# A change to a kernel

A Trainium2 kernel in Tile for eight cores. Each change is traced through the code before it is run; then its result is given, and at the end why.

## The inputs

From the reference program:

~~~python
kernel_name = 'mk_xattn_seq_d1_seqx_r2_6139e0'
~~~

The reference program's inputs, by name, type and shape, before any split over the cores:

~~~text
x: bfloat16 [4, 1024, 512]
ctx_1024: bfloat16 [4, 1024, 512]
L0_xattn_qkv_w: bfloat16 [1536, 512]
L0_xattn_sa_out_w: bfloat16 [512, 512]
L0_xattn_sa_out_b: bfloat16 [512]
L0_xattn_r_w1: bfloat16 [128, 512]
L0_xattn_r_b1: bfloat16 [128]
L0_xattn_r_w2: bfloat16 [1, 128]
L0_xattn_r_b2: bfloat16 [1]
L0_xattn_ca_in_w: bfloat16 [1536, 512]
L0_xattn_ca_in_b: bfloat16 [1536]
L0_xattn_ca_out_w: bfloat16 [512, 512]
L0_xattn_ca_out_b: bfloat16 [512]
L0_xattn_ff_w1: bfloat16 [2048, 512]
L0_xattn_ff_b1: bfloat16 [2048]
L0_xattn_ff_w2: bfloat16 [512, 2048]
L0_xattn_ff_b2: bfloat16 [512]
L0_xattn_n1_g: bfloat16 [512]
L0_xattn_n1_b: bfloat16 [512]
L0_xattn_n2_g: bfloat16 [512]
L0_xattn_n2_b: bfloat16 [512]
L0_xattn_n3_g: bfloat16 [512]
L0_xattn_n3_b: bfloat16 [512]
~~~

## The kernel

This version passes the check below.

~~~python
from contextlib import ExitStack
import concourse.bass as bass
import concourse.tile as tile
from concourse import mybir
from concourse.kernels.custom_comms.mesh import tile_mesh_allgather_device
F32 = mybir.dt.float32
BF = mybir.dt.bfloat16
ACTF = mybir.ActivationFunctionType
ALU = mybir.AluOpType
ENG = mybir.EngineType
EPS = 1e-5
P = "L0_xattn_"
def input_shard_spec():
    return {"ctx_1024": (("core_a", "core_b"), None, None)}
class Fillers:
    def __init__(self):
        self.gens = []
        self.tick = 0
    def add(self, gen, front=False):
        ent = [gen, 0]
        if front:
            ent.append(True)
            n = sum(1 for e in self.gens if len(e) > 2)
            self.gens.insert(n, ent)
        else:
            self.gens.append(ent)
        return ent
    def _step(self, ent):
        try:
            d = next(ent[0])
            ent[1] = self.tick + (d or 0)
            return True
        except StopIteration:
            self.gens.remove(ent)
            return False
    def pull(self, n=1):
        for _ in range(n):
            self.tick += 1
            for ent in list(self.gens):
                if ent[1] >= self.tick:
                    continue
                if self._step(ent):
                    break
    def ensure(self, ent):
        while ent in self.gens:
            self.tick += 1
            self._step(ent)
    def until(self, ent):
        while ent in self.gens:
            self.pull(1)
def kernel(tc, ins, outs):
    nc = tc.nc
    out = outs[0]
    x = ins["x"]
    ctx = ins["ctx_1024"]
    W = {k[len(P):]: v for k, v in ins.items() if k.startswith(P)}
    pid = nc.partition_id()
    bidx = pid // 2
    h = pid % 2
    with ExitStack() as es:
        cp = es.enter_context(tc.tile_pool(name="cp", bufs=1))
        wk = es.enter_context(tc.tile_pool(name="wk", bufs=3))
        scp = es.enter_context(tc.tile_pool(name="scp", bufs=3, space=bass.MemoryType.PSUM))
        mmp = es.enter_context(tc.tile_pool(name="mmp", bufs=2, space=bass.MemoryType.PSUM))
        def sc_tile(dt=F32):
            return scp.tile([128, 1024 if dt == F32 else 2048], dt, tag="sc", name="sc")
        def mm_tile(dt=F32):
            return mmp.tile([128, 512 if dt == F32 else 1024], dt, tag="mm", name="mm")
        es.enter_context(tc.manual_schedule(engines={ENG.PE, ENG.Activation, ENG.SP, ENG.DVE, ENG.Pool}))
        xall = wk.tile([128, 4, 2, 512], BF, name="xall", tag="big8", bufs=2)
        xv = x.rearrange("b (s j p) d -> b j p s d", j=2, p=128)
        def load_x(s0, s1):
            for j, hh in ((0, h), (1, 1 - h)):
                nc.sync.dma_start(out=xall[:, s0:s1, j, :],
                                  in_=xv[bass.ds(bidx, 1), bass.ds(hh, 1)][0, 0][:, s0:s1, :])
        def wT(name, rows, r0=0, tname=None):
            src = W[name]
            t = cp.tile([128, src.shape[1] // 128, rows], BF, name=tname or name)
            nc.sync.dma_start_transpose(out=t[:], in_=src[r0:r0 + rows, :])
            return t
        def load_rows(eng, names, tname):
            t = cp.tile([64, 128], BF, name=tname)
            o = 0
            for name, n in names:
                src = W[name] if name != "r_w2" else W[name][0]
                eng.dma_start(out=t[o:o + n, :], in_=src.rearrange("(c p) -> c p", p=128))
                col[name] = (o, n)
                o += n
            return t, o
        col = {}
        pro1, np1 = load_rows(nc.scalar, [("n1_g", 4), ("n1_b", 4)], "pro1")
        def brow(name, lo, n):
            t = cp.tile([128, n], BF, name=name + "_b%d" % lo)
            nc.sync.dma_start(out=t[:], in_=W[name][lo:lo + n].partition_broadcast(128))
            return t
        load_x(0, 1)
        wkT = wT("qkv_w", 512, 512, "wkT")
        wqT = wT("qkv_w", 512, 0, "wqT")
        wvT = wT("qkv_w", 512, 1024, "wvT")
        load_x(1, 2)
        x0 = wk.tile([128, 8, 512], BF, name="x0", tag="big8", bufs=2)
        x0v = x[0].rearrange("(t p) d -> p t d", p=128)
        for q in range(2):
            nc.sync.dma_start(out=x0[:, 4 * q:4 * q + 4, :], in_=x0v[:, 4 * q:4 * q + 4, :])
        load_x(2, 4)
        rw1T = wT("r_w1", 128)
        pro2, np2 = load_rows(nc.sync, [("r_b1", 1), ("r_w2", 1), ("n2_g", 4), ("n2_b", 4), ("n3_g", 4), ("n3_b", 4),
                                        ("ca_in_b", 12), ("ff_b1", 16)], "pro2")
        rb2b = cp.tile([128, 1], BF, name="rb2b")
        nc.sync.dma_start(out=rb2b[:], in_=W["r_b2"][0:1].partition_broadcast(128))
        ctxT = cp.tile([128, 4, 1024], BF, name="ctxT")
        nc.sync.dma_start_transpose(out=ctxT[:], in_=ctx[0])
        cvT = wT("ca_in_w", 512, 1024, "cvT")
        sob = brow("sa_out_b", 0, 512)
        soT = wT("sa_out_w", 512)
        cob = brow("ca_out_b", 0, 512)
        coT = wT("ca_out_w", 512)
        ckT = wT("ca_in_w", 512, 512, "ckT")
        cqT = wT("ca_in_w", 512, 0, "cqT")
        fb2 = brow("ff_b2", 0, 512)
        f1T = wT("ff_w1", 2048)
        f2T = wT("ff_w2", 512)
        ones = cp.tile([128, 512], BF, name="ones")
        nc.vector.memset(ones[:], 1.0)
        mhalf = cp.tile([128, 8], F32, name="mhalf")
        nc.vector.memset(mhalf[:], -0.5)
        hc = cp.tile([128, 2], F32, name="hc")
        nc.vector.memset(hc[:, 0:1], 0.0)
        nc.vector.memset(hc[:, 1:2], 1.0)
        ident = cp.tile([128, 128], BF, name="ident")
        nc.gpsimd.affine_select(out=ident[:], in_=ones[:, 0:128], pattern=[[1, 128]], compare_op=ALU.is_equal,
                                fill=0.0, base=0, channel_multiplier=-1)
        msk = cp.tile([128, 2, 128], BF, name="msk")
        nc.gpsimd.affine_select(out=msk[:, 0, :], in_=ones[:, 0:128], pattern=[[1, 128]], compare_op=ALU.is_ge,
                                fill=0.0, base=0, channel_multiplier=-1)
        ii = cp.tile([128, 4], F32, name="ii")
        nc.gpsimd.iota(ii[:], pattern=[[256, 4]], base=1, channel_multiplier=1, allow_small_or_imprecise_dtypes=True)
        hcol = cp.tile([128, 1], F32, name="hcol")
        nc.vector.tensor_copy(out=hcol[:], in_=hc[:, bass.ds(h, 1)])
        nc.vector.tensor_scalar(out=msk[:, 1, :], in0=ones[:, 0:128], scalar1=hcol[:], scalar2=None, op0=ALU.mult)
        rowinv = cp.tile([128, 4], F32, name="rowinv")
        nc.vector.scalar_tensor_tensor(out=rowinv[:], in0=hcol[:].to_broadcast([128, 4]), scalar=128.0, in1=ii[:],
                                       op0=ALU.mult, op1=ALU.add)
        nc.vector.reciprocal(out=rowinv[:], in_=rowinv[:])
        warm = sc_tile()
        for i in range(8):
            nc.tensor.matmul(warm[:, 0:512], lhsT=ones[:, 0:128], rhs=ones[:], start=True, stop=True)
        par = cp.tile([128, 64], F32, name="par")
        def params(pro, n, o):
            pp = mm_tile(BF)
            nc.tensor.transpose(pp[:, 0:n], pro[0:n, :], ident[0:n, 0:n])
            nc.vector.tensor_copy(out=par[:, o:o + n], in_=pp[:, 0:n])
        def pc(name, base=8):
            return par[:, base + col[name][0]:base + col[name][0] + col[name][1]]
        g1, b1n, rb1, rw2 = pc("n1_g", 0), pc("n1_b", 0), pc("r_b1"), pc("r_w2")
        g2, b2n, g3, b3n = pc("n2_g"), pc("n2_b"), pc("n3_g"), pc("n3_b")
        cibf, fb1 = pc("ca_in_b"), pc("ff_b1")
        def ln_stats(srcs, name):
            n = len(srcs)
            st = wk.tile([128, n, 6], F32, name="st" + name, tag="st%d" % n)
            mv = wk.tile([128, n, 2], F32, name="mv" + name, tag="mv%d" % n)
            for i, s in enumerate(srcs):
                nc.vector.bn_stats(out=st[:, i, :], in_=s)
            for i in range(n):
                nc.vector.bn_aggr(out=mv[:, i, :], in_=st[:, i, :])
            ve = wk.tile([128, n], F32, name="ve" + name, tag="ve%d" % n)
            nc.vector.tensor_scalar(out=ve[:], in0=mv[:, :, 1], scalar1=EPS, scalar2=None, op0=ALU.add)
            rs = wk.tile([128, n], F32, name="rs" + name, tag="rs%d" % n)
            nc.gpsimd.tensor_tensor(out=rs[:], in0=ve[:], in1=mhalf[:, 0:n], op=ALU.pow)
            return mv, rs
        def normalize(dst, src, mv, rs, i):
            nc.vector.tensor_scalar(out=dst, in0=src, scalar1=mv[:, i, 0:1], scalar2=rs[:, i:i + 1],
                                    op0=ALU.subtract, op1=ALU.mult)
        KT = cp.tile([128, 4, 8, 128], BF, name="KT")
        QT = cp.tile([128, 4, 4, 128], BF, name="QT")
        Va = cp.tile([128, 8, 16, 33], BF, name="Va")
        VM = cp.tile([128, 8, 528], BF, name="VM")
        KcT = cp.tile([128, 4, 1024], BF, name="KcT")
        QcT = cp.tile([128, 4, 4, 128], BF, name="QcT")
        Vc = cp.tile([128, 8, 16, 33], BF, name="Vc")
        res = cp.tile([128, 4, 512], F32, name="res")
        denall = cp.tile([128, 2, 4, 16], F32, name="denall")
        nc.gpsimd.memset(Va[:, :, :, 32:33], 1.0)
        def evac(eng, dst, src):
            if eng == 0:
                nc.vector.tensor_copy(out=dst, in_=src)
            else:
                nc.scalar.copy(out=dst, in_=src)
        xns = {}
        def g_ln1(s):
            mv, rs = ln_stats([xall[:, s, j, :] for j in range(2)], "l1%d" % s)
            yield 2
            if s % 2 == 0:
                xns[s // 2] = wk.tile([128, 2, 2, 512], BF, name="xn", tag="w4", bufs=2)
            xn = xns[s // 2]
            for j in range(2):
                normalize(xn[:, s % 2, j, :], xall[:, s, j, :], mv, rs, j)
            yield 1
        rst = {}
        def g_rstats():
            st = cp.tile([128, 4, 6], F32, name="rst")
            mv0 = cp.tile([128, 8, 2], F32, name="mv0")
            sq = cp.tile([128, 2, 4], F32, name="rsq")
            for i in range(4):
                junk = wk.tile([128, 512], BF, name="junk", tag="a1", bufs=5)
                nc.scalar.activation(out=junk[:], in_=x0[:, i, :], func=ACTF.Copy, accum_out=sq[:, 0, i:i + 1])
                junk2 = wk.tile([128, 512], BF, name="junk", tag="a1", bufs=5)
                nc.scalar.activation(out=junk2[:], in_=x0[:, i, :], func=ACTF.Square, accum_out=sq[:, 1, i:i + 1])
                nc.vector.bn_stats(out=st[:, i, :], in_=x0[:, 4 + i, :])
                nc.vector.bn_aggr(out=mv0[:, 4 + i, :], in_=st[:, i, :])
                yield 0
            nc.vector.tensor_scalar(out=sq[:], in0=sq[:], scalar1=1.0 / 512, scalar2=None, op0=ALU.mult)
            nc.vector.tensor_copy(out=mv0[:, 0:4, 0], in_=sq[:, 0, :])
            m2 = cp.tile([128, 4], F32, name="m2")
            nc.vector.tensor_tensor(out=m2[:], in0=sq[:, 0, :], in1=sq[:, 0, :], op=ALU.mult)
            nc.vector.tensor_tensor(out=mv0[:, 0:4, 1], in0=sq[:, 1, :], in1=m2[:], op=ALU.subtract)
            ve = cp.tile([128, 8], F32, name="ve0")
            nc.vector.tensor_scalar(out=ve[:], in0=mv0[:, :, 1], scalar1=EPS, scalar2=None, op0=ALU.add)
            rs0 = cp.tile([128, 8], F32, name="rs0")
            nc.gpsimd.tensor_tensor(out=rs0[:], in0=ve[:], in1=mhalf[:], op=ALU.pow)
            rst["mv"], rst["rs"] = mv0, rs0
            yield 2
        def g_proj(s, ps_of):
            xn = xns[s // 2][:, s % 2]
            xT = wk.tile([128, 4, 2, 128], BF, name="xT", tag="xT", bufs=2)
            pt = ps_of(BF)
            for dc in range(4):
                for j in range(2):
                    nc.tensor.transpose(pt[:, (dc * 2 + j) * 128:(dc * 2 + j + 1) * 128],
                                        xn[:, j, dc * 128:(dc + 1) * 128], ident[:])
            for dc in range(4):
                src = pt[:, dc * 256:(dc + 1) * 256].rearrange("p (a b) -> p a b", a=2)
                if dc % 2:
                    nc.scalar.activation(out=xT[:, dc], in_=src, func=ACTF.Identity, scale=g1[:, dc:dc + 1],
                                         bias=b1n[:, dc:dc + 1])
                else:
                    nc.vector.tensor_scalar(out=xT[:, dc], in0=src, scalar1=g1[:, dc:dc + 1],
                                            scalar2=b1n[:, dc:dc + 1], op0=ALU.mult, op1=ALU.add)
            yield 1
            for op in range(2):
                ps = ps_of()
                for o2 in range(2):
                    oc = 2 * op + o2
                    for dc in range(4):
                        nc.tensor.matmul(ps[:, o2 * 256:o2 * 256 + 256], lhsT=wkT[:, dc, oc * 128:(oc + 1) * 128],
                                         rhs=xT[:, dc], start=dc == 0, stop=dc == 3)
                dst = KT[:, 2 * op:2 * op + 2, 2 * s:2 * s + 2, :].rearrange("p a b c -> p a (b c)")
                src = ps[:, 0:512].rearrange("p (a b) -> p a b", a=2)
                evac(1 if op else 0, dst, src)
                yield 0
            ps = ps_of()
            for oc in range(4):
                for dc in range(4):
                    nc.tensor.matmul(ps[:, oc * 128:oc * 128 + 128], lhsT=wqT[:, dc, oc * 128:(oc + 1) * 128],
                                     rhs=xT[:, dc, 0, :], start=dc == 0, stop=dc == 3)
            nc.vector.tensor_copy(out=QT[:, :, s, :], in_=ps[:, 0:512].rearrange("p (a b) -> p a b", a=4))
            yield 0
            for j in range(2):
                pos = 2 * s + j
                ps = ps_of()
                for dc in range(4):
                    nc.tensor.matmul(ps[:, 0:512], lhsT=xT[:, dc, j, :], rhs=wvT[:, dc, :], start=dc == 0, stop=dc == 3)
                src = ps[:, 0:512].rearrange("p (a b) -> p a b", a=16)
                evac(1 - j, Va[:, pos, :, 0:32], src)
                yield 0
        kpos = cp.tile([128, 4, 2], F32, name="kpos")
        nkeep = cp.tile([128, 4], F32, name="nkeep")
        usc = cp.tile([128, 4], F32, name="usc")
        def hilo(src, n, name):
            t = cp.tile([128, n, 2, 16], BF, name="hl" + name)
            l = cp.tile([128, n, 16], F32, name="hll" + name)
            nc.vector.tensor_copy(out=t[:, :, 0, :], in_=src)
            nc.vector.tensor_tensor(out=l[:], in0=src, in1=t[:, :, 0, :], op=ALU.subtract)
            nc.vector.tensor_copy(out=t[:, :, 1, :], in_=l[:])
            return t
        def g_router():
            mv0, rs0 = rst["mv"], rst["rs"]
            params(pro2, np2, 8)
            rb2 = cp.tile([128, 1], F32, name="rb2")
            nc.vector.tensor_copy(out=rb2[:], in_=rb2b[:])
            rw = cp.tile([128, 2, 8], F32, name="rw")
            nc.vector.tensor_scalar(out=rw[:, 0, :], in0=rs0[:], scalar1=1.0 / 64, scalar2=None, op0=ALU.mult)
            nc.vector.scalar_tensor_tensor(out=rw[:, 1, :], in0=rw[:, 0, :], scalar=-1.0, in1=mv0[:, :, 0],
                                           op0=ALU.mult, op1=ALU.mult)
            wts = cp.tile([128, 2, 8, 4], BF, name="wts")
            nc.vector.memset(wts[:], 0.0)
            hi = cp.tile([128, 2, 8], BF, name="hi")
            lo = cp.tile([128, 2, 8], F32, name="lo")
            nc.vector.tensor_copy(out=hi[:], in_=rw[:])
            nc.vector.tensor_tensor(out=lo[:], in0=rw[:], in1=hi[:], op=ALU.subtract)
            for b in range(2):
                pr = slice(64 * b, 64 * b + 64)
                nc.vector.tensor_copy(out=wts[pr, :, :, b], in_=hi[pr])
                nc.vector.tensor_copy(out=wts[pr, :, :, 2 + b], in_=lo[pr])
            ps = mm_tile()
            v = ps[:, 0:128].rearrange("p (c t k) -> p c t k", c=4, t=8)
            first = True
            for dc in range(4):
                for t in range(8):
                    nc.tensor.matmul(v[:, dc, t, :], lhsT=x0[:, t, dc * 128:(dc + 1) * 128], rhs=wts[:, 0, t, :],
                                     start=first, stop=False, skip_group_check=True)
                    first = False
                nc.tensor.matmul(ps[:, dc * 32:dc * 32 + 32], lhsT=ones[:, 0:128],
                                 rhs=wts[:, 1].rearrange("p a b -> p (a b)"),
                                 start=False, stop=True, skip_group_check=True)
            xb = cp.tile([128, 4, 8, 4], F32, name="xb")
            nc.vector.tensor_copy(out=xb[:].rearrange("p a b c -> p (a b c)"), in_=ps[:, 0:128])
            xbs = cp.tile([128, 4, 8, 2], F32, name="xbs")
            nc.vector.tensor_tensor(out=xbs[:], in0=xb[:, :, :, 0:2], in1=xb[:, :, :, 2:4], op=ALU.add)
            xbf = xbs[:].rearrange("p a b c -> p a (b c)")
            nc.vector.tensor_tensor(out=xbf, in0=xbf, in1=g1.unsqueeze(2).to_broadcast([128, 4, 16]), op=ALU.mult)
            nc.vector.tensor_tensor(out=xbf, in0=xbf, in1=b1n.unsqueeze(2).to_broadcast([128, 4, 16]), op=ALU.add)
            xbh = hilo(xbf, 4, "x")
            yield 1
            ps = mm_tile()
            for oc in range(4):
                for dc in range(4):
                    nc.tensor.matmul(ps[:, oc * 32:oc * 32 + 32], lhsT=wkT[:, dc, oc * 128:(oc + 1) * 128],
                                     rhs=xbh[:, dc, :, :], start=dc == 0, stop=dc == 3)
            brs = cp.tile([128, 4, 2, 16], F32, name="brs")
            nc.vector.tensor_copy(out=brs[:].rearrange("p a b c -> p (a b c)"), in_=ps[:, 0:128])
            br = cp.tile([128, 4, 16], F32, name="br")
            nc.vector.tensor_tensor(out=br[:], in0=brs[:, :, 0, :], in1=brs[:, :, 1, :], op=ALU.add)
            brh = hilo(br[:], 4, "b")
            yield 1
            ps = mm_tile()
            for oc in range(4):
                nc.tensor.matmul(ps[:, 0:32], lhsT=rw1T[:, oc, :], rhs=brh[:, oc, :, :], start=oc == 0, stop=oc == 3)
            hds = cp.tile([128, 32], F32, name="hds")
            nc.vector.tensor_copy(out=hds[:], in_=ps[:, 0:32])
            hd = cp.tile([128, 1, 16], F32, name="hd")
            nc.vector.tensor_tensor(out=hd[:, 0, :], in0=hds[:, 0:16], in1=hds[:, 16:32], op=ALU.add)
            nc.vector.tensor_scalar(out=hd[:, 0, :], in0=hd[:, 0, :], scalar1=rb1, scalar2=0.0, op0=ALU.add, op1=ALU.max)
            nc.vector.tensor_scalar(out=hd[:, 0, :], in0=hd[:, 0, :], scalar1=rw2, scalar2=None, op0=ALU.mult)
            hdh = hilo(hd[:], 1, "h")
            yield 1
            ps = mm_tile()
            nc.tensor.matmul(ps[:, 0:32], lhsT=ones[:, 0:128], rhs=hdh[:, 0, :, :], start=True, stop=True)
            rsb = cp.tile([128, 32], F32, name="rsb")
            nc.vector.tensor_copy(out=rsb[:], in_=ps[:, 0:32])
            rr = cp.tile([128, 16], F32, name="rr")
            nc.vector.scalar_tensor_tensor(out=rr[:], in0=rsb[:, 0:16], scalar=rb2[:], in1=rsb[:, 16:32],
                                           op0=ALU.add, op1=ALU.add)
            nc.vector.tensor_scalar(out=rr[:], in0=rr[:], scalar1=0.0, scalar2=None, op0=ALU.is_gt)
            kt = cp.tile([128, 4, 2], F32, name="kt")
            for b in range(2):
                pr = slice(64 * b, 64 * b + 64)
                nc.vector.tensor_copy(out=kt[pr].rearrange("p a b -> p (a b)"),
                                      in_=rr[pr, :].rearrange("p (t b) -> p t b", b=2)[:, :, b])
            kd = cp.tile([128, 4], F32, name="kd")
            nc.vector.tensor_tensor(out=kd[:], in0=kt[:, :, 1], in1=kt[:, :, 0], op=ALU.subtract)
            nc.vector.tensor_scalar(out=kd[:], in0=kd[:], scalar1=hcol[:], scalar2=None, op0=ALU.mult)
            nc.vector.tensor_tensor(out=kpos[:, :, 0], in0=kt[:, :, 0], in1=kd[:], op=ALU.add)
            nc.vector.tensor_tensor(out=kpos[:, :, 1], in0=kt[:, :, 1], in1=kd[:], op=ALU.subtract)
            nc.vector.tensor_scalar(out=nkeep[:], in0=kpos[:, :, 0], scalar1=-1.0, scalar2=1.0, op0=ALU.mult, op1=ALU.add)
            nc.vector.tensor_tensor(out=usc[:], in0=nkeep[:], in1=rowinv[:], op=ALU.mult)
            yield 0
        VS = cp.tile([128, 3, 16, 32], BF, name="VS")
        VMh = {}
        def mask_V(s):
            for j in range(2):
                pos = 2 * s + j
                nc.vector.tensor_scalar(out=VM[:, pos, :], in0=Va[:, pos].rearrange("p a b -> p (a b)"),
                                        scalar1=kpos[:, s, j:j + 1], scalar2=None, op0=ALU.mult)
            t = wk.tile([128, 528], BF, name="VMh", tag="VMh", bufs=2)
            nc.vector.tensor_scalar(out=t[:], in0=VM[:, 2 * s + 1, :], scalar1=hcol[:], scalar2=None, op0=ALU.mult)
            VMh[s] = t
            nc.gpsimd.tensor_tensor(out=res[:, s, :], in0=xall[:, s, 0, :], in1=sob[:], op=ALU.add)
            if s < 3:
                nc.gpsimd.tensor_tensor(out=VS[:, s], in0=Va[:, 2 * s, :, 0:32], in1=Va[:, 2 * s + 1, :, 0:32], op=ALU.add)
                if s:
                    nc.gpsimd.tensor_tensor(out=VS[:, s], in0=VS[:, s], in1=VS[:, s - 1], op=ALU.add)
        def g_U(s):
            ps = mm_tile()
            nc.tensor.matmul(ps[:], lhsT=msk[:, 0, :], rhs=Va[:, 2 * s, :, 0:32], start=True, stop=False)
            if s:
                nc.tensor.matmul(ps[:], lhsT=ones[:, 0:128], rhs=VS[:, s - 1], start=False, stop=False)
            nc.tensor.matmul(ps[:], lhsT=msk[:, 1, :], rhs=Va[:, 2 * s + 1, :, 0:32], start=False, stop=True)
            U = wk.tile([128, 512], BF, name="U", tag="U", bufs=2)
            U_t[s] = U
            nc.vector.tensor_scalar(out=U[:], in0=ps[:], scalar1=usc[:, s:s + 1], scalar2=None, op0=ALU.mult)
            yield 0
        def g_crossK(oc):
            for half in range(2):
                ps = mm_tile()
                for dc in range(4):
                    nc.tensor.matmul(ps[:], lhsT=ckT[:, dc, oc * 128:(oc + 1) * 128],
                                     rhs=ctxT[:, dc, 512 * half:512 * half + 512], start=dc == 0, stop=dc == 3)
                dst, bk = KcT[:, oc, 512 * half:512 * half + 512], cibf[:, 4 + oc:5 + oc]
                if half:
                    nc.scalar.activation(out=dst, in_=ps[:], func=ACTF.Identity, bias=bk)
                else:
                    nc.vector.tensor_scalar(out=dst, in0=ps[:], scalar1=bk, scalar2=None, op0=ALU.add)
                yield 0
        cobv = cp.tile([128, 512], F32, name="cobv")
        def g_crossV():
            for k in range(8):
                ps = mm_tile()
                for dc in range(4):
                    nc.tensor.matmul(ps[:], lhsT=ctxT[:, dc, k * 128:(k + 1) * 128], rhs=cvT[:, dc, :],
                                     start=dc == 0, stop=dc == 3)
                evac(k % 2, Vc[:, k, :, 0:32], ps[:].rearrange("p (a b) -> p a b", a=16))
                yield 0
        def g_cobv():
            bvc = cp.tile([128, 4, 128], BF, name="bvc")
            nc.vector.tensor_copy(out=bvc[:], in_=cibf[:, 8:12].unsqueeze(2).to_broadcast([128, 4, 128]))
            ps = mm_tile()
            for t in range(4):
                nc.tensor.matmul(ps[:], lhsT=bvc[:, t, :], rhs=coT[:, t, :], start=t == 0, stop=t == 3)
            nc.vector.tensor_tensor(out=cobv[:], in0=ps[:], in1=cob[:], op=ALU.add)
            yield 0
        def batch(phase, s, t, poss):
            tiles = [sc_tile(), sc_tile()]
            dbl = phase == 0 and s == 0
            n = 4 if dbl else len(poss)
            for tt in range(2 if dbl else 1):
                for jj, pos in enumerate(poss):
                    for i in range(4):
                        pr = slice(32 * i, 32 * i + 32)
                        lhsT = KT[pr, t + tt, pos, :] if phase == 0 else KcT[pr, t, pos * 128:(pos + 1) * 128]
                        q = (QT if phase == 0 else QcT)[pr, t + tt, s, :]
                        o = (i % 2) * 512 + (2 * tt + jj) * 128
                        nc.tensor.matmul(tiles[i // 2][:, o:o + 128], lhsT=lhsT, rhs=q, start=True, stop=True,
                                         tile_position=(32 * i, 0), skip_group_check=True)
            sc = 512.0 ** -0.5 if phase == 0 else 32.0 ** -0.5
            pts = []
            for i in range(2):
                pt = wk.tile([128, 2, 4, 128], BF, name="pt", tag="pt", bufs=9)
                nc.scalar.activation(out=pt[:, :, 0:n, :].rearrange("p a b c -> p a (b c)"),
                                     in_=tiles[i][:].rearrange("p (a b) -> p a b", a=2)[:, :, 0:n * 128],
                                     func=ACTF.Exp, scale=sc)
                if phase == 0 and poss[-1] == 2 * s + 1:
                    for k in (0, 2) if dbl else (n - 2,):
                        w = pt[:, :, k, :]
                        nc.gpsimd.affine_select(out=w, in_=w, pattern=[[0, 2], [1, 128]], compare_op=ALU.is_ge,
                                                fill=0.0, base=0, channel_multiplier=-1)
                pts.append(pt)
            return poss, pts
        attn_t = {}
        U_t = {}
        def pv(phase, s, t, batches):
            off = 2 * (t % 2) if phase == 0 and s == 0 else 0
            accT = mm_tile()
            acc = accT[:, 0:132].rearrange("p (b c) -> p b c", b=4)
            first = True
            n = sum(len(b[0]) for b in batches)
            for i in range(4):
                k = 0
                for poss, pts in batches:
                    for jj, pos in enumerate(poss):
                        hd_ = 4 * t + i
                        if phase:
                            rhs = Vc[:, pos, hd_, :]
                        elif pos == 2 * s + 1:
                            rhs = VMh[s][:, hd_ * 33:hd_ * 33 + 33]
                        else:
                            rhs = VM[:, pos, hd_ * 33:hd_ * 33 + 33]
                        k += 1
                        nc.tensor.matmul(acc[:, i, :], lhsT=pts[i // 2][:, i % 2, jj + off, :], rhs=rhs,
                                         start=first, stop=k == n, skip_group_check=True)
                        first = False
            if (phase, s) not in attn_t:
                attn_t[phase, s] = wk.tile([128, 512], BF, name="attn", tag="a1", bufs=5)
            attn = attn_t[phase, s]
            den = denall[:, phase, s, 4 * t:4 * t + 4]
            rec = wk.tile([128, 4], F32, name="rec", tag="rec")
            av = attn[:, 128 * t:128 * t + 128].rearrange("p (a b) -> p a b", a=4)
            rb = rec[:].unsqueeze(2).to_broadcast([128, 4, 32])
            if phase == 0:
                nc.vector.tensor_scalar(out=den, in0=acc[:, :, 32], scalar1=nkeep[:, s:s + 1], scalar2=None, op0=ALU.add)
                nc.vector.reciprocal(out=rec[:], in_=den)
                nc.vector.tensor_scalar(out=rec[:], in0=rec[:], scalar1=kpos[:, s, 0:1], scalar2=None, op0=ALU.mult)
                tmp = wk.tile([128, 4, 32], F32, name="tmpa", tag="tmpa")
                nc.vector.tensor_tensor(out=tmp[:], in0=acc[:, :, 0:32], in1=rb, op=ALU.mult)
                nc.gpsimd.tensor_tensor(out=av, in0=tmp[:],
                                        in1=U_t[s][:, 128 * t:128 * t + 128].rearrange("p (a b) -> p a b", a=4), op=ALU.add)
            else:
                nc.vector.tensor_copy(out=den, in_=acc[:, :, 32])
                nc.vector.reciprocal(out=rec[:], in_=den)
                nc.vector.tensor_tensor(out=av, in0=acc[:, :, 0:32], in1=rb, op=ALU.mult)
        def transp4(src, g=None, b=None):
            pt = mm_tile(BF)
            for dc in range(4):
                nc.tensor.transpose(pt[:, dc * 128:dc * 128 + 128], src[:, dc * 128:dc * 128 + 128], ident[:])
            o = wk.tile([128, 4, 128], BF, name="tr", tag="tr", bufs=3)
            if g is None:
                nc.vector.tensor_copy(out=o[:].rearrange("p a b -> p (a b)"), in_=pt[:, 0:512])
            else:
                for dc in range(4):
                    nc.vector.tensor_scalar(out=o[:, dc, :], in0=pt[:, dc * 128:dc * 128 + 128],
                                            scalar1=g[:, dc:dc + 1], scalar2=b[:, dc:dc + 1], op0=ALU.mult, op1=ALU.add)
            return o
        def proj_res(phase, s, aT, w):
            ps = mm_tile()
            for t in range(4):
                nc.tensor.matmul(ps[:], lhsT=aT[:, t, :], rhs=w[:, t, :], start=t == 0, stop=t == 3)
            nc.vector.tensor_tensor(out=res[:, s, :], in0=ps[:], in1=res[:, s, :], op=ALU.add)
        def ln_a(s, name):
            return ln_stats([res[:, s, :]], name)
        def ln_b(s, mvrs, bias):
            y = wk.tile([128, 512], BF, name="y", tag="a1", bufs=5)
            normalize(y[:], res[:, s, :], mvrs[0], mvrs[1], 0)
            nc.gpsimd.tensor_tensor(out=res[:, s, :], in0=res[:, s, :], in1=bias[:], op=ALU.add)
            return y
        def g_chain0(s):
            aT = transp4(attn_t[0, s])
            yield 1
            proj_res(0, s, aT, soT)
            mvrs = ln_a(s, "l2")
            yield 1
            F.ensure(cobv_e)
            y = ln_b(s, mvrs, cobv)
            yield 1
            yT = transp4(y, g2, b2n)
            yield 1
            ps = mm_tile()
            for oc in range(4):
                for dc in range(4):
                    nc.tensor.matmul(ps[:, oc * 128:oc * 128 + 128], lhsT=cqT[:, dc, oc * 128:(oc + 1) * 128],
                                     rhs=yT[:, dc, :], start=dc == 0, stop=dc == 3)
            nc.vector.tensor_tensor(out=QcT[:, :, s, :], in0=ps[:].rearrange("p (a b) -> p a b", a=4),
                                    in1=cibf[:, 0:4].unsqueeze(2).to_broadcast([128, 4, 128]), op=ALU.add)
            yield 0
        ov = out.rearrange("b (s j p) d -> b s p j d", j=2, p=128)
        def g_chain1(s, last):
            aT = transp4(attn_t[1, s])
            yield 1
            proj_res(1, s, aT, coT)
            mvrs = ln_a(s, "l3")
            yield 1
            y = ln_b(s, mvrs, fb2)
            yield 1
            yT = transp4(y, g3, b3n)
            yield 1
            hT = wk.tile([128, 16, 128], BF, name="hT", tag="w4", bufs=2)
            for fq in range(4):
                ps = sc_tile() if last and fq % 2 else mm_tile()
                for f in range(4):
                    fc = 4 * fq + f
                    for dc in range(4):
                        nc.tensor.matmul(ps[:, f * 128:f * 128 + 128], lhsT=f1T[:, dc, fc * 128:(fc + 1) * 128],
                                         rhs=yT[:, dc, :], start=dc == 0, stop=dc == 3)
                for f in range(4):
                    fc = 4 * fq + f
                    if last and f % 2:
                        nc.scalar.activation(out=hT[:, fc, :], in_=ps[:, f * 128:f * 128 + 128], func=ACTF.Relu,
                                             bias=fb1[:, fc:fc + 1])
                    else:
                        nc.vector.tensor_scalar(out=hT[:, fc, :], in0=ps[:, f * 128:f * 128 + 128],
                                                scalar1=fb1[:, fc:fc + 1], scalar2=0.0, op0=ALU.add, op1=ALU.max)
                yield 0
            for lo, hi in ((0, 8), (8, 16)) if not last else ((0, 16),):
                ps = mm_tile()
                for fc in range(lo, hi):
                    nc.tensor.matmul(ps[:], lhsT=hT[:, fc, :], rhs=f2T[:, fc, :], start=fc == lo, stop=fc == hi - 1)
                if hi < 16:
                    nc.vector.tensor_tensor(out=res[:, s, :], in0=ps[:], in1=res[:, s, :], op=ALU.add)
                    yield 0
            ofin = wk.tile([128, 512], BF, name="ofin", tag="a1", bufs=5)
            nc.vector.tensor_tensor(out=ofin[:], in0=ps[:], in1=res[:, s, :], op=ALU.add)
            every = wk.tile([128, 8, 512], BF, name="every", tag="big8", bufs=2)
            tile_mesh_allgather_device(tc, every[:], ofin[:], "R p f -> S p R f", replica_groups=[list(range(8))])
            for b in range(4):
                nc.sync.dma_start(out=ov[b, s], in_=every[:, 2 * b:2 * b + 2, :])
            yield 0
        F = Fillers()
        l0 = g_ln1(0)
        next(l0)
        params(pro1, np1, 0)
        for _ in l0:
            pass
        F.ensure(F.add(g_proj(0, sc_tile)))
        nc.gpsimd.memset(Vc[:, :, :, 32:33], 1.0)
        def g_seq(*mks):
            for mk in mks:
                yield from mk()
        router = F.add(g_seq(g_rstats, g_router))
        projs = [None]
        for s in range(1, 4):
            projs.append(F.add(g_seq(lambda s=s: g_ln1(s), lambda s=s: g_proj(s, mm_tile))))
        cobv_e = F.add(g_cobv())
        crossV = F.add(g_crossV())
        crossK = [F.add(g_crossK(oc)) for oc in range(4)]
        chains0 = {}
        pend = []
        groups = [(ph, s, t) for ph in range(2) for s in range(4) for t in range(4)]
        def flush_pv():
            phase, s, t, bs = pend.pop(0)
            if phase == 0 and t == 0:
                F.until(router)
                mask_V(s)
                F.ensure(F.add(g_U(s), front=True))
            pv(phase, s, t, bs)
            if t == 3:
                if phase == 0:
                    chains0[s] = F.add(g_chain0(s), front=True)
                else:
                    F.add(g_chain1(s, s == 3), front=True)
        for gi, (phase, s, t) in enumerate(groups):
            if phase == 0 and t == 0 and s:
                F.until(projs[s])
            if phase == 1:
                if t == 0:
                    while any(p[0] == 0 and p[1] <= s for p in pend):
                        flush_pv()
                    F.until(chains0[s])
                if s == 0:
                    if t == 0:
                        F.until(crossV)
                    F.until(crossK[t])
            if phase == 0 and s == 0:
                if t % 2 == 0:
                    dbl = batch(0, 0, t, [0, 1])
                pend.append((phase, s, t, [dbl]))
                continue
            poss = list(range(2 * s + 2)) if phase == 0 else list(range(8))
            chunks = [poss[i:i + 4] for i in range(0, len(poss), 4)]
            bs = []
            for ci, ch in enumerate(chunks):
                used = sum(2 * len(p[3]) for p in pend if p[:2] != (0, 0)) + 2 * len(bs)
                used += 2 * len({p[2] // 2 for p in pend if p[:2] == (0, 0)})
                while pend and used + 2 > 9 - 1:
                    flush_pv()
                    used = sum(2 * len(p[3]) for p in pend if p[:2] != (0, 0)) + 2 * len(bs)
                    used += 2 * len({p[2] // 2 for p in pend if p[:2] == (0, 0)})
                bs.append(batch(phase, s, t, ch))
                if ci == 0 and router not in F.gens:
                    k = 0
                    while pend and k < 2:
                        flush_pv()
                        k += 1
                F.pull(3 if phase == 0 else 2 if s in (0, 3) or ci == 0 else 1)
            pend.append((phase, s, t, bs))
        while pend:
            flush_pv()
        while F.gens:
            F.pull(1)
~~~

## The check

Each version is built for the chip and then run in the instruction-level simulator with its race detector on. The run must end, and the outputs must be finite and agree with the reference within bounds. A version can fail by a data race, a semaphore race, a deadlock, NaN or inf, wrong values, a read of memory that it has not written, or a refusal by the build. The simulator fills memory that was never written with NaN and refuses most reads of bytes that still belong to an earlier tile. Tile gives a tile its slot at its first write; tiles of one tag take their slots in the order in which the code first writes them, while other ready work may be reordered; a deadlock over slots is found when the kernel is built. The race detector takes semaphore waits and drains, with what follows from them, as order. Queue order serves between TensorE's matmuls and transposes, except in the row-tile case below; on another engine it does not order a compute instruction's write after an earlier compute instruction's read, whatever the distance. It also counts as data races, when nothing orders them, two engines on one PSUM bank and 32-partition quadrant, reads included; two matmuls from different row tiles of one tiling mode into one bank and quadrant; and two Pool instructions in which different Q7 cores both read or both write the same 16 partitions, the cores being counted from each operand's start partition. A wait on an engine's compute instruction covers its earlier compute instructions. Most reads of SBUF or PSUM bytes last written under another tensor's name are refused, padding included.

## Change 1, to the kernel above

~~~diff
--- before.py
+++ after.py
@@ -12,15 +12,16 @@
 P = "L0_xattn_"
 def input_shard_spec():
     return {"ctx_1024": (("core_a", "core_b"), None, None)}
+PACK2 = [("r_b1", 1), ("r_w2", 1), ("n2_g", 4), ("n2_b", 4), ("n3_g", 4), ("n3_b", 4), ("ca_in_b", 12),
+         ("ff_b1", 16)]
 class Fillers:
     def __init__(self):
         self.gens = []
         self.tick = 0
-    def add(self, gen, front=False):
-        ent = [gen, 0]
+    def add(self, gen, front=False, after=(), delay=0):
+        ent = [gen, self.tick + delay, after, front]
         if front:
-            ent.append(True)
-            n = sum(1 for e in self.gens if len(e) > 2)
+            n = sum(1 for e in self.gens if e[3])
             self.gens.insert(n, ent)
         else:
             self.gens.append(ent)
@@ -37,7 +38,7 @@
         for _ in range(n):
             self.tick += 1
             for ent in list(self.gens):
-                if ent[1] >= self.tick:
+                if ent[1] >= self.tick or any(e in self.gens for e in ent[2]):
                     continue
                 if self._step(ent):
                     break
@@ -88,36 +89,33 @@
                 o += n
             return t, o
         col = {}
+        o = 0
+        for name, n in PACK2:
+            col[name] = (o, n)
+            o += n
         pro1, np1 = load_rows(nc.scalar, [("n1_g", 4), ("n1_b", 4)], "pro1")
         def brow(name, lo, n):
             t = cp.tile([128, n], BF, name=name + "_b%d" % lo)
-            nc.sync.dma_start(out=t[:], in_=W[name][lo:lo + n].partition_broadcast(128))
+            nc.gpsimd.dma_start(out=t[:], in_=W[name][lo:lo + n].partition_broadcast(128))
             return t
         load_x(0, 1)
         wkT = wT("qkv_w", 512, 512, "wkT")
         wqT = wT("qkv_w", 512, 0, "wqT")
+        load_x(1, 2)
         wvT = wT("qkv_w", 512, 1024, "wvT")
-        load_x(1, 2)
         x0 = wk.tile([128, 8, 512], BF, name="x0", tag="big8", bufs=2)
         x0v = x[0].rearrange("(t p) d -> p t d", p=128)
         for q in range(2):
             nc.sync.dma_start(out=x0[:, 4 * q:4 * q + 4, :], in_=x0v[:, 4 * q:4 * q + 4, :])
         load_x(2, 4)
         rw1T = wT("r_w1", 128)
-        pro2, np2 = load_rows(nc.sync, [("r_b1", 1), ("r_w2", 1), ("n2_g", 4), ("n2_b", 4), ("n3_g", 4), ("n3_b", 4),
-                                        ("ca_in_b", 12), ("ff_b1", 16)], "pro2")
-        rb2b = cp.tile([128, 1], BF, name="rb2b")
-        nc.sync.dma_start(out=rb2b[:], in_=W["r_b2"][0:1].partition_broadcast(128))
         ctxT = cp.tile([128, 4, 1024], BF, name="ctxT")
         nc.sync.dma_start_transpose(out=ctxT[:], in_=ctx[0])
         cvT = wT("ca_in_w", 512, 1024, "cvT")
-        sob = brow("sa_out_b", 0, 512)
         soT = wT("sa_out_w", 512)
-        cob = brow("ca_out_b", 0, 512)
         coT = wT("ca_out_w", 512)
         ckT = wT("ca_in_w", 512, 512, "ckT")
         cqT = wT("ca_in_w", 512, 0, "cqT")
-        fb2 = brow("ff_b2", 0, 512)
         f1T = wT("ff_w1", 2048)
         f2T = wT("ff_w2", 512)
         ones = cp.tile([128, 512], BF, name="ones")
@@ -143,7 +141,7 @@
                                        op0=ALU.mult, op1=ALU.add)
         nc.vector.reciprocal(out=rowinv[:], in_=rowinv[:])
         warm = sc_tile()
-        for i in range(8):
+        for i in range(18):
             nc.tensor.matmul(warm[:, 0:512], lhsT=ones[:, 0:128], rhs=ones[:], start=True, stop=True)
         par = cp.tile([128, 64], F32, name="par")
         def params(pro, n, o):
@@ -208,7 +206,7 @@
                 nc.scalar.activation(out=junk2[:], in_=x0[:, i, :], func=ACTF.Square, accum_out=sq[:, 1, i:i + 1])
                 nc.vector.bn_stats(out=st[:, i, :], in_=x0[:, 4 + i, :])
                 nc.vector.bn_aggr(out=mv0[:, 4 + i, :], in_=st[:, i, :])
-                yield 0
+                yield 1
             nc.vector.tensor_scalar(out=sq[:], in0=sq[:], scalar1=1.0 / 512, scalar2=None, op0=ALU.mult)
             nc.vector.tensor_copy(out=mv0[:, 0:4, 0], in_=sq[:, 0, :])
             m2 = cp.tile([128, 4], F32, name="m2")
@@ -275,7 +273,6 @@
             return t
         def g_router():
             mv0, rs0 = rst["mv"], rst["rs"]
-            params(pro2, np2, 8)
             rb2 = cp.tile([128, 1], F32, name="rb2")
             nc.vector.tensor_copy(out=rb2[:], in_=rb2b[:])
             rw = cp.tile([128, 2, 8], F32, name="rw")
@@ -371,6 +368,8 @@
                 if s:
                     nc.gpsimd.tensor_tensor(out=VS[:, s], in0=VS[:, s], in1=VS[:, s - 1], op=ALU.add)
         def g_U(s):
+            mask_V(s)
+            yield 0
             ps = mm_tile()
             nc.tensor.matmul(ps[:], lhsT=msk[:, 0, :], rhs=Va[:, 2 * s, :, 0:32], start=True, stop=False)
             if s:
@@ -404,6 +403,7 @@
         def g_cobv():
             bvc = cp.tile([128, 4, 128], BF, name="bvc")
             nc.vector.tensor_copy(out=bvc[:], in_=cibf[:, 8:12].unsqueeze(2).to_broadcast([128, 4, 128]))
+            yield 2
             ps = mm_tile()
             for t in range(4):
                 nc.tensor.matmul(ps[:], lhsT=bvc[:, t, :], rhs=coT[:, t, :], start=t == 0, stop=t == 3)
@@ -508,7 +508,6 @@
             proj_res(0, s, aT, soT)
             mvrs = ln_a(s, "l2")
             yield 1
-            F.ensure(cobv_e)
             y = ln_b(s, mvrs, cobv)
             yield 1
             yT = transp4(y, g2, b2n)
@@ -566,36 +565,53 @@
         F = Fillers()
         l0 = g_ln1(0)
         next(l0)
+        pro2, np2 = load_rows(nc.gpsimd, PACK2, "pro2")
+        rb2b = cp.tile([128, 1], BF, name="rb2b")
+        nc.gpsimd.dma_start(out=rb2b[:], in_=W["r_b2"][0:1].partition_broadcast(128))
         params(pro1, np1, 0)
         for _ in l0:
             pass
         F.ensure(F.add(g_proj(0, sc_tile)))
-        nc.gpsimd.memset(Vc[:, :, :, 32:33], 1.0)
         def g_seq(*mks):
             for mk in mks:
                 yield from mk()
-        router = F.add(g_seq(g_rstats, g_router))
-        projs = [None]
-        for s in range(1, 4):
-            projs.append(F.add(g_seq(lambda s=s: g_ln1(s), lambda s=s: g_proj(s, mm_tile))))
-        cobv_e = F.add(g_cobv())
-        crossV = F.add(g_crossV())
-        crossK = [F.add(g_crossK(oc)) for oc in range(4)]
+        def g_params():
+            params(pro2, np2, 8)
+            yield 1
+        def g_late():
+            nc.gpsimd.memset(Vc[:, :, :, 32:33], 1.0)
+            yield 0
+        def mkproj(s, after=()):
+            return F.add(g_seq(lambda: g_ln1(s), lambda: g_proj(s, mm_tile)), after=after)
+        projs = [None, mkproj(1)]
+        par_e = F.add(g_params(), delay=4)
+        router = F.add(g_seq(g_rstats, g_router), after=[par_e])
+        sob = brow("sa_out_b", 0, 512)
+        cob = brow("ca_out_b", 0, 512)
+        fb2 = brow("ff_b2", 0, 512)
+        us = [F.add(g_U(0), after=[router])]
+        us.append(F.add(g_U(1), after=[router, projs[1], us[0]]))
+        projs.append(mkproj(2, [projs[1]]))
+        us.append(F.add(g_U(2), after=[router, projs[2], us[1]]))
+        cobv_e = F.add(g_cobv(), after=[par_e, projs[2]])
+        projs.append(mkproj(3, [projs[2]]))
+        us.append(F.add(g_U(3), after=[router, projs[3], us[2]]))
+        late = F.add(g_late())
+        crossV = F.add(g_crossV(), after=[late, projs[2]])
+        crossK = [F.add(g_crossK(oc), after=[par_e, projs[2]]) for oc in range(4)]
         chains0 = {}
         pend = []
         groups = [(ph, s, t) for ph in range(2) for s in range(4) for t in range(4)]
         def flush_pv():
             phase, s, t, bs = pend.pop(0)
             if phase == 0 and t == 0:
-                F.until(router)
-                mask_V(s)
-                F.ensure(F.add(g_U(s), front=True))
+                F.until(us[s])
             pv(phase, s, t, bs)
             if t == 3:
                 if phase == 0:
-                    chains0[s] = F.add(g_chain0(s), front=True)
+                    chains0[s] = F.add(g_chain0(s), front=True, delay=2, after=[cobv_e])
                 else:
-                    F.add(g_chain1(s, s == 3), front=True)
+                    F.add(g_chain1(s, s == 3), front=True, delay=1)
         for gi, (phase, s, t) in enumerate(groups):
             if phase == 0 and t == 0 and s:
                 F.until(projs[s])
~~~

### Trace

Step 1. Hunks in order.
- `PACK2` moves to module level, and `Fillers.add` gains `after` and `delay`. Entries become four-element lists, and `pull` skips a blocked entry.
- `col` is filled early. `brow`, pro2 and rb2b loads go from the sync queue to gpsimd and are placed later. `load_x(1, 2)` moves ahead of wvT.
- Warm matmuls rise from 8 to 18. `g_rstats` yields 1.
- `params(pro2...)` leaves `g_router` for `g_params`. The Vc ones memset goes to `g_late`.
- `mask_V(s)` moves into `g_U` (tags VMh and U, bufs 2 each). `g_cobv` yields 2 in its middle. `F.ensure(cobv_e)` is replaced by `after=[cobv_e]`.
- The filler list is rebuilt with dependencies, and `flush_pv` uses `F.until(us[s])`.

Step 2. Names. `pc("r_b1")` runs before pro2 is loaded, so `col` must already exist. The early loop gives r_b1 (0,1), r_w2 (1,1), n2_g (2,4) up to ff_b1 (30,16), 46 rows in all. `load_rows` later writes the same pairs. pro2 is [64,128], and 46 rows fit. With base 8 the last par column is 53 of 64. `rb2b`, `sob`, `cob` and `fb2` are assigned in `kernel` before the first `pull`, which is the first place their closures can run.

Step 3. Are the gpsimd DMAs legal? Sources are DRAM, destinations are SBUF tiles of the same dtype that the sync DMAs filled, with no transpose. A source may repeat, per the DMA page of the Trainium skill; each destination element is named once. The same page says that a transpose next to ordinary DMAs needs nothing, so overlap with the sync transposes is no fault. The tiles are fresh cp tiles, so no slot wait blocks the Pool queue. Readers are ordered by Tile's tracking.

Step 4. `Fillers`. `ent = [gen, self.tick + delay, after, front]`; `ent in self.gens` compares distinct generators first, so no two entries look equal. The `after` graph: par_e has none; router←par_e; us0←router; us1←proj1, us0; proj2←proj1; us2←proj2, us1; cobv←par_e, proj2; proj3←proj2; us3←proj3, us2; crossV←late, proj2; crossK←par_e, proj2; chain0←cobv. It has no cycle, so each `until` ends.

Step 5. The sharp question: `VMh` and `U` have two slots and `mask_V(2)` may now be issued ahead of `flush_pv`. If it comes before pv(0,0,3), DVE would wait for a release that sits behind it. The ticks have to be run. The ensured proj0 takes 7 steps, so tick is 7 and par_e waits for tick 12.

Step 6. Group (0,1,0) calls `F.until(projs[1])`. Tick 8: proj1 LN (resumes at 11). Tick 9: late memset. Tick 10: late ends. 11: proj1 normalize. 12: params. 13: proj1 transposes. 14: par_e ends, router i=0. 15 to 19: proj1's K, Q and V steps. 20: proj1 ends, router i=1. Then used is 4, the batch is issued and three pulls follow: 21 proj2 LN, 22 router i=2, 23 nothing. Group (0,1,1): used 6, batch; 24 router i=3, 25 proj2 normalize, 26 rstats tail.

Step 7. Group (0,1,2): used is 8, and 10 exceeds 8, so `flush_pv` pops (0,0,0) and runs `F.until(us[0])`. Router and proj2 alternate from tick 27 to 35. Tick 36: router ends, us0 does `mask_V(0)`. Tick 37: U(0). Tick 38: us0 ends and us1 does `mask_V(1)`, the second VMh slot. us0 is gone, and pv(0,0,0) is issued. Used is still 8, so pv(0,0,1) is flushed too. After the batch the router is gone, so two more flushes issue pv(0,0,2) and pv(0,0,3). Only then do ticks 39 to 41 run: U(1), then proj2's V steps.

Step 8. Group (0,1,3): pv(0,1,0) and pv(0,1,1) are flushed, then tick 42 ends proj2 and does `mask_V(2)`, tick 43 U(2). Every reader of VMh[0] and U[0] was issued in step 7, so both slots come free. Tick 44: us2 ends, cobv writes bvc.

Step 9. Next pair: us3 against slot 1. Group (0,2,0) flushes pv(0,1,2) and pv(0,1,3) before its pulls, and proj3 takes its first step only at tick 45. us3 needs proj3 finished, so VMh[1] and U[1] are free by then. The suspicion of step 5 is closed by the flush order.

Step 10. Does held-back chain0 starve other tags? chain0(0) waits for cobv: tick 47 runs its matmuls, tick 48 removes it, tick 49 starts chain0(0) and tick 50 chain0(1). Live a1 tiles are then two attn tiles, with the junk tiles long written; bufs are 5. Each chain holds one `tr` tile across a yield, and two or three chains fit bufs 3. `mm_tile` users are evacuated within their own step.

Step 11. Other tags. xn[1] is written at tick 25 while xn[0] still has its slot; w4 has two. hT comes in phase 1, after `F.until(projs[3])`. `every` needs the slot of xall or x0: their last readers, `mask_V(3)` and router, precede pv(0,3,0). pt accounting is untouched, with at most 8 counted against 9 slots.

Step 12. Reads before writes. kpos, usc and nkeep come from router, which precedes every us. VS[s-1] comes from us[s-1]. `res[:, s]` is written in `mask_V(s)`, before chain0(s). cibf and g2 come after par_e, which crossK, cobv and router name and chain0 inherits. Vc column 32 comes from late, before crossV, and phase 1 does `F.until(crossV)`. rb2b is loaded before the router copies it.

Step 13. PSUM. The extra warm matmuls are TensorE writes into one bank with `start=True`, never read, in queue order and with no row-tile position. Row tiles in `batch` keep separate banks. Pool compute work still starts at partition 0 in each operand, so cores keep their own 16 partitions.

Step 14. Weighing: no fault is found. The riskiest new access is `mask_V(2)` writing the VMh slot of step 0, closed by `while pend and k < 2: flush_pv()` in group (0,1,2), which issues pv(0,0,3) before tick 42. The remaining doubt is in slot handling across interleaved chains. The forecast is a pass.

Verdict before the run: it passes the check (chance of passing: 88 in 100).

### Result

The version passed the check.

## Why change 1 passed

A near version read memory that it had not written, or went out of bounds:

~~~text
concourse.bass_interp.WorkerFailure: Worker process crashed during simulation: 1 (exit code 1), 2 (exit code 1), 3 (exit code 1), 4 (exit code 1), 5 (exit code 1), 6 (exit code 1), 7 (exit code 1), 8 (exit code 1)
Worker 1 raised RuntimeError: Attempt to read data for sbuf tensor par_190 (id: 29) accessed memory that's uninitialized
(The other workers' errors are in this exception's `raised`, and on stderr.)
~~~

From that version to this one:

~~~diff
--- before.py
+++ after.py
@@ -592,12 +592,12 @@
         us = [F.add(g_U(0), after=[router])]
         us.append(F.add(g_U(1), after=[router, projs[1], us[0]]))
-        projs.append(mkproj(2))
+        projs.append(mkproj(2, [projs[1]]))
         us.append(F.add(g_U(2), after=[router, projs[2], us[1]]))
-        cobv_e = F.add(g_cobv())
-        projs.append(mkproj(3))
+        cobv_e = F.add(g_cobv(), after=[par_e, projs[2]])
+        projs.append(mkproj(3, [projs[2]]))
         us.append(F.add(g_U(3), after=[router, projs[3], us[2]]))
         late = F.add(g_late())
-        crossV = F.add(g_crossV(), after=[late])
-        crossK = [F.add(g_crossK(oc)) for oc in range(4)]
+        crossV = F.add(g_crossV(), after=[late, projs[2]])
+        crossK = [F.add(g_crossK(oc), after=[par_e, projs[2]]) for oc in range(4)]
         chains0 = {}
         pend = []
~~~

The change moves `params(pro2, np2, 8)` out of `g_router` into `g_params`, so the fill of `par[:, 8:54]` becomes one filler among many. Tile's read-after-write order can only follow a write the code has already issued, so every reader of those columns must be issued after it. Three entries now say so directly: `g_cobv(), after=[par_e, projs[2]]`, `g_crossK(oc), after=[par_e, projs[2]]` and the router's `after=[par_e]`. `pull` enforces this by skipping entries whose `after` is still in `self.gens`.

The near version had plain `F.add(g_cobv())` and `F.add(g_crossK(oc))`. `par_e` is added at tick 7 with `delay=4`, so it steps first at tick 12. Tick 8 goes to projection 1. At tick 9, with that one asleep, the ungated projection 2 steps. At tick 10 both sleep, and `g_cobv` copies `cibf[:, 8:12]`, that is `par[:, 34:38]`, while only `par[:, 0:8]` has been written. The message names `par_190` as uninitialized; that copy is the only read of the unwritten columns before tick 12.

The kernel before the change named no such dependency. There `router` headed the list: its statistics took ticks 8 to 12, projections 1 and 2 took 13 and 14, and `params` came at 15, before `g_cobv` was reached.

On a chip. No chip run of this version is shown, and a pass in the simulator leaves that open.

The trace in hindsight. The forecast was right. Step 12 decided it: it names `par_e` as the gate of crossK, cobv and router and as inherited by the first chains; the near version had the router's edge and lacked those of crossK and cobv. It did so in one line, while most counting went to the VMh slots. Recounted: proj0's 7 steps, params at tick 12, `mask_V(2)` at 42, cobv's matmuls at 47, and par's last column 53 all hold. In step 7's alternation tick 28 steps nothing. The pass settles the doubt left in step 14 about slots across interleaved chains, for this build and simulator. No step rested on left-out lines.

To carry over. When a parameter fill moves into its own delayed entry of a cooperative scheduler, list every closure that reads the filled columns and check that each waits for that entry, directly or through another. Walk the ticks for those that do not.
